# Linear-attention transformer layer with feature-routed mixture-of-experts feed-forward

A Trainium2 kernel in raw Bass, and a series of changes to it. Each change is traced through the code, then its result is given.

The kernel processes 2048 tokens in four steps of 512, with PE, Scalar, Vector and GpSimd working on chunked linear attention, layer norms and routing, while SP stores each token's residual and normalised rows to `rows_d`. GpSimd derives the expert and the place of each token of the first two steps, and 23 slots of 128 tokens then cover the eight experts. For each slot GpSimd gathers rows, Scalar and PE transpose them, PE runs `hidden`, with fp16 high and low parts, and `second_layer`, Scalar and Vector apply the bias and relu, and Vector's `finish` applies the gate and adds the residual before a scatter to the output. Slots alternate between two sets of buffers and PSUM banks chosen by `k`. PE, Scalar and Vector each run their own loop of pairs and a short tail, and counted semaphores such as `pe_w1`, `act_hid`, `dve_hid`, `pe_y2` and `y_free` order the engines.

## The inputs

The reference program's inputs, by name, type and shape:

~~~text
L0_attn_x: float32 [2, 1024, 128]
L0_attn_W_qkv: float32 [384, 128]
L0_attn_W_out: float32 [128, 128]
L0_ffn_W1: float32 [8, 128, 512]
L0_ffn_b1: float32 [8, 512]
L0_ffn_W2: float32 [8, 512, 128]
L0_ffn_b2: float32 [8, 128]
L0_c: float32 [2, 128]
L0_wmod: float32 [128, 768]
~~~

## The kernel

This version passes the check below. Parts that the changes do not touch are left out, as marked.

~~~python
from contextlib import ExitStack
import concourse.bass as bass
from concourse import mybir
F32 = mybir.dt.float32
F16 = mybir.dt.float16
I32 = mybir.dt.int32
ALU = mybir.AluOpType
ACT = mybir.ActivationFunctionType
AX = mybir.AxisListType
P = 128
B, L, E = 2, 1024, 128
HEADS = 16
D = E // HEADS
CHUNK = 32
HALF = 4
HALVES = L // (P * HALF)
STEPS = B * HALVES
TILES = B * L // P
CPT = P // CHUNK
CPH = HALF * CPT
HG = P // CHUNK
GROUPS = HEADS // HG
GW = HG * D + HG
NUM = HG * D
OW = GROUPS * GW
EXPERTS = 8
FF = 512
FC = FF // P
SLOTS = TILES + EXPERTS - 1
PLACES = TILES
NO_PLACE = EXPERTS * PLACES
LN_EPS = 1e-5
SCALE = float(D) ** -0.5
RSQRT_SEED = float(0x5F3759DF)
W = HALF * P
SPREAD = 32.0
def build(nc, x_d, wqkv_d, wout_d, w1_d, b1_d, w2_d, b2_d, c_d, wmod_d, out_d):
    rows_d = nc.dram_tensor("rows_x1_h2", (B * L, 2 * E), F32, kind="Internal").ap()
    with ExitStack() as ctx:
        def sb(name, shape, dtype=F32):
            return ctx.enter_context(nc.sbuf_tensor(name, [P, *shape], dtype))
        def sem(name):
            return ctx.enter_context(nc.semaphore(name))
        ps = ctx.enter_context(nc.psum_tensor("ps", [P, 8, 512], F32))
# ... lines 45 to 80 left out
        den_mask = sb("den_mask", [HG])
        def two(name, shape, dtype=F32):
            return [sb(f"{name}{h}", shape, dtype) for h in range(2)]
        def one(name, shape, dtype=F32):
            return [sb(name, shape, dtype)] * 2
# ... lines 86 to 128 left out
        gate_sgn = a_t[0][:, :].rearrange("p (b k e) -> p b k e", b=B, k=2)
        rt_s = two("rt_s", [2 * HALF])
        rt_t = two("rt_t", [2 * HALF])
        rt_i = two("rt_i", [2 * HALF], I32)
        rt_f = two("rt_f", [2 * HALF])
        rt_m = two("rt_m", [2 * HALF])
        rt_g = sb("rt_g", [TILES])
        rt_r = two("rt_r", [2 * HALF])
        rt_k = two("rt_k", [2 * HALF])
        rt_i2 = sb("rt_i2", [2 * HALF], I32)
        rt_i3 = sb("rt_i3", [2 * HALF], I32)
        onehot = sb("onehot", [TILES, EXPERTS], F16)
        earlier = sb("earlier", [STEPS - 1, EXPERTS], F16)
        rank_sb = sb("rank_sb", [HALF, EXPERTS])
        rank8 = two("rank8", [2 * HALF, EXPERTS])
        oh_place = two("oh_place", [2 * HALF, P], F16)
        oh_token = two("oh_token", [2 * HALF, P], F16)
        table = sb("table", [P])
        table16 = sb("table16", [P], F16)
        total = sb("total", [EXPERTS])
        tot_i = sb("tot_i", [EXPERTS], I32)
        tiles_of = sb("tiles_of", [EXPERTS])
        ends = two("ends", [EXPERTS])
        passed = sb("passed", [SLOTS, EXPERTS])
        weighed = sb("weighed", [SLOTS, EXPERTS])
# ... lines 154 to 164 left out
        dst_i = sb("dst_i", [SLOTS], I32)
        second = sb("second", [SLOTS])
        first = sb("first", [SLOTS])
        got = arena[:, :].rearrange("p (n a e) -> p n a e", n=SLOTS, a=2)
        h_row = two("h_row", [E])
        h_hi = two("h_hi", [P], F16)
        h_lo = two("h_lo", [P], F16)
        w1_now = [flat[:, k * 2 * FF:(k + 1) * 2 * FF].bitcast(F16).rearrange("p (x a f) -> p x a f", x=2, a=2)
                  for k in range(2)]
        hid = [part[0][:, :, :, :].rearrange("p t c o -> p (t c o)")[:, k * 2 * FF:(k + 1) * 2 * FF]
               .rearrange("p (x c t) -> p x c t", x=2, c=FC) for k in range(2)]
        b2_now = kx_all[:, :, :, :, :, :].rearrange("p a h c k m -> p (a h c k m)").bitcast(F32)[:, 0:SLOTS * E] \
            .rearrange("p (n e) -> p n e", n=SLOTS)
        b1_now = sb("b1_now", [SLOTS, 2 * FC])
        y_b = sb("y_b", [E])
        gate_a = sb("gate_a", [E])
        gate_b = sb("gate_b", [E])
        y_g = sb("y_g", [E])
        done = got[:, :, 0, :]
        in_small = sem("in_small")
        in_x0 = sem("in_x0")
        in_x = sem("in_x")
        in_w1 = sem("in_w1")
        in_w2 = sem("in_w2")
        in_b2 = sem("in_b2")
        const = sem("const")
        masks = sem("masks")
        setup_pe = sem("setup_pe")
# ... lines 193 to 241 left out
        dve_run = sem("dve_run")
        pe_total = sem("pe_total")
        dve_pick = sem("dve_pick")
        pe_slots = sem("pe_slots")
        dve_slots = sem("dve_slots")
        rows_out = sem("rows_out")
        gathered_even = sem("gathered_even")
        gathered_odd = sem("gathered_odd")
        gathered = (gathered_even, gathered_odd)
        act_row = sem("act_row")
        pe_hT = sem("pe_hT")
        act_hT = sem("act_hT")
        act_w1hi = sem("act_w1hi")
        pool_w1lo = sem("pool_w1lo")
        act_bias = sem("act_bias")
        dve_w1 = sem("dve_w1")
        dve_hlo = sem("dve_hlo")
        pe_w1 = sem("pe_w1")
        act_hid = sem("act_hid")
        dve_hid = sem("dve_hid")
        pe_y2 = sem("pe_y2")
        y_free = sem("y_free")
        dve_done = sem("dve_done")
        scattered = sem("scattered")
        turns = sem("turns")
        def wait_alone(eng, semaphore, value):
            eng.wait_ge(semaphore, value)
            eng.sem_inc(turns, 1)
        TURNS = range(-1, STEPS + 1)
        def parts_of(u):
            return u + 1 < STEPS, 0 <= u < STEPS, u > 0
        def banks_of(s):
            return (3, 2, 0, 1, 5) if s == 0 else (3, 2, 3, 2, 3)
        block = ctx.enter_context(nc.Block())
        @block.sync
        def _(sp):
            with nc.allow_non_contiguous_dma(reason="rows of experts"):
                sp.dma_start(x_all[:, 0:HALF, :], x_d[0:W, :].rearrange("(t p) e -> p t e", p=P)).then_inc(in_x0, 16)
                sp.dma_start(c_rows[0:B, :], c_d).then_inc(in_small, 16)
                sp.dma_start(wqkv[:, :, :], wqkv_d.rearrange("(g o) e -> o g e", o=P)).then_inc(in_small, 16)
                sp.dma_start(wmod[:, :], wmod_d).then_inc(in_small, 16)
                sp.dma_start(wout[:, :], wout_d).then_inc(in_small, 16)
                sp.dma_start(b1_rows[0:EXPERTS * FC, :], b1_d.rearrange("e (c p) -> (e c) p", p=P)).then_inc(in_small, 16)
                sp.dma_start(x_all[:, HALF:, :], x_d[W:, :].rearrange("(t p) e -> p t e", p=P)).then_inc(in_x, 16)
                sp.dma_start(b2[:, 0:EXPERTS, :], b2_d.rearrange("e d -> (e d)").partition_broadcast(P)
                             .rearrange("p (e d) -> p e d", d=E)).then_inc(in_b2, 16)
                sp.dma_start(b2[:, EXPERTS, :], b2_d[0, :].partition_broadcast(P)).then_inc(in_b2, 16)
                w1_v = w1_d.rearrange("e d f -> d e f")
                w2_v = w2_d.rearrange("e (c p) d -> p e c d", p=P)
                for e in range(EXPERTS):
                    sp.dma_start(w1[:, e, :], w1_v[:, e, :]).then_inc(in_w1, 16)
                    sp.dma_start(w2[:, e, :, :], w2_v[:, e, :, :]).then_inc(in_w2, 16)
                sp.dma_start(w1[:, EXPERTS, :], w1_v[:, 0, :]).then_inc(in_w1, 16)
                sp.dma_start(w2[:, EXPERTS, :, :], w2_v[:, 0, :, :]).then_inc(in_w2, 16)
                for s in range(STEPS):
                    sp.wait_ge(dve_h2, s + 1)
                    if s:
                        sp.wait_ge(rows_out, 16 * s)
                    sp.dma_start(rows_d[s * W:(s + 1) * W, :].rearrange("(t p) c -> p t c", p=P),
                                 rows[s % 2][:, :, :, :].rearrange("p t a e -> p t (a e)")).then_inc(rows_out, 16)
                sp.wait_ge(rows_out, 16 * STEPS)
        @block.gpsimd
        def _(pool):
# ... lines 305 to 307 left out
            g.memset(ones[:, :], 1.0)
            g.memset(causal[:, :], SCALE / SPREAD ** 2)
            imprecise = dict(allow_small_or_imprecise_dtypes=True)
            g.iota(iota_row[:, :], pattern=[[1, P]], base=0, channel_multiplier=0, **imprecise)
# ... lines 312 to 316 left out
            g.iota(col_head[:, :, NUM:GW], pattern=[[HG, GROUPS], [1, HG]], base=0, channel_multiplier=0,
                   **imprecise)
            pool.drain()
            g.affine_select(out=ident[:, :], in_=ident[:, :], compare_op=ALU.not_equal, fill=1.0, base=0,
                            pattern=[[-1, P]], channel_multiplier=1)
# ... lines 322 to 332 left out
            def floor(y, f, i, m):
                g.tensor_copy(i, y)
                pool.drain()
                g.tensor_copy(f, i)
                pool.drain()
                g.tensor_tensor(m, f, y, ALU.subtract)
                pool.drain()
                g.tensor_scalar(m, m, 0.0, None, ALU.is_gt)
                pool.drain()
                g.tensor_tensor(f, f, m, ALU.subtract)
                pool.drain()
            def rest(x, f, divisor, out, m):
                g.tensor_scalar(m, f, -float(divisor), None, ALU.mult)
                pool.drain()
                g.tensor_tensor(out, x, m, ALU.add)
                pool.drain()
            def expert_of(c):
                h2 = rows[c % 2][:, :, 1, :]
                x, t, i, f, m = (buf[0][:, 0:HALF] for buf in (rt_s, rt_t, rt_i, rt_f, rt_m))
                k = rt_g[:, c * HALF:(c + 1) * HALF]
                g.tensor_tensor(x, h2[:, :, 0], h2[:, :, 1], ALU.add)
                pool.drain()
                g.tensor_scalar(k, x, 0.0, 2.0, ALU.is_ge, ALU.mult)
                pool.drain()
                g.tensor_scalar(k, k, -1.0, None, ALU.add)
                pool.drain()
                g.tensor_tensor(t, x, k, ALU.mult)
                pool.drain()
                floor(t, f, i, m)
                g.tensor_tensor(x, f, k, ALU.mult)
                pool.drain()
                g.tensor_scalar(t, x, 1.0 / EXPERTS, None, ALU.mult)
                pool.drain()
                floor(t, f, i, m)
                rest(x, f, EXPERTS, k, m)
                for j in range(HALF):
                    g.tensor_scalar(onehot[:, c * HALF + j, :], iota_row[:, 0:EXPERTS], k[:, j:j + 1], None, ALU.is_equal)
                pool.drain()
                for j in range(HALF):
                    last = g.tensor_tensor(earlier[:, c + 1, :], earlier[:, c if j == 0 else c + 1, :],
                                           onehot[:, c * HALF + j, :], ALU.add)
                    if j < HALF - 1:
                        pool.drain()
                return last
            def place_of(c):
                x, t, i, f, m, k = (buf[0][:, 0:HALF] for buf in (rt_r, rt_t, rt_i, rt_f, rt_m, rt_k))
                tiles, r8 = slice(c * HALF, (c + 1) * HALF), rank8[0][:, 0:HALF, :]
                g.tensor_tensor(r8, rank_sb[:, :, :], onehot[:, tiles, :], ALU.mult)
                pool.drain()
                for n in (EXPERTS // 2, EXPERTS // 4):
                    g.tensor_tensor(r8[:, :, 0:n], r8[:, :, 0:n], r8[:, :, n:2 * n], ALU.add)
                    pool.drain()
                g.tensor_tensor(x, r8[:, :, 0], r8[:, :, 1], ALU.add)
                pool.drain()
                g.tensor_scalar(t, x, 1.0 / P, None, ALU.mult)
                pool.drain()
                floor(t, f, i, m)
                rest(x, f, P, t, m)
                g.tensor_scalar(k, rt_g[:, tiles], float(PLACES), None, ALU.mult)
                pool.drain()
                g.tensor_tensor(k, k, f, ALU.add)
                pool.drain()
                for j in range(HALF):
                    tile = c * HALF + j
                    g.tensor_scalar(oh_place[0][:, j, :], iota_row[:, :], t[:, j:j + 1], None, ALU.is_equal)
                    last = g.tensor_scalar(oh_token[0][:, j, :], iota_row[:, :], k[:, j:j + 1],
                                           token1[:, tile:tile + 1], ALU.is_equal, ALU.mult)
                return last
            def norm_x(s):
                if s >= 2:
                    pool.wait_ge(pe_xT, s - 1)
                for j in range(HALF):
                    t = s * HALF + j
                    last = g.tensor_scalar(xn[s % 2][:, j, :], x_all[:, t, :], mean_var[:, t, 0:1], rstd[:, t:t + 1],
                                           ALU.subtract, ALU.mult)
                last.then_inc(pool_xn, 1)
            pool.wait_ge(in_x, 16)
            pool.wait_ge(dve_stats, 1)
            norm_x(1)
            norm_x(2)
            for c in range(STEPS - 2):
                pool.wait_ge(dve_h2, c + 1)
                expert_of(c).then_inc(pool_oh, 1)
                if c == 0:
                    norm_x(3)
            for c in range(STEPS - 2):
                pool.wait_ge(act_rank, c + 1)
                if c:
                    pool.wait_ge(pe_perm, c)
                place_of(c).then_inc(pool_v, 1)
            pool.wait_ge(act_w1hi, 1)
            g.tensor_scalar(w1[:, :, :], w1[:, :, :], SPREAD, None, ALU.mult)
            pool.drain()
            g.tensor_tensor(w1_parts[:, :, 1, :], w1[:, :, :], w1_parts[:, :, 0, :], ALU.subtract).then_inc(pool_w1lo, 1)
            pool.wait_ge(rows_out, 16 * STEPS)
            pool.wait_ge(dve_slots, 1)
            def gather(n):
                if n >= 2:
                    pool.wait_ge(gathered[n % 2], 16 * (n // 2))
                g.indirect_dma_start(out=got[:, n, :, :].rearrange("p a e -> p (a e)"), out_offset=None,
                                     in_=rows_d, in_offset=bass.IndirectOffsetOnAxis(ap=src_i[:, n:n + 1], axis=0)
                                     ).then_inc(gathered[n % 2], 16)
            ahead = 4
            for n in range(ahead):
                gather(n)
            for n in range(SLOTS):
                if n + ahead < SLOTS:
                    gather(n + ahead)
                pool.wait_ge(dve_done, n + 1)
                g.indirect_dma_start(out=out_d, out_offset=bass.IndirectOffsetOnAxis(ap=dst_i[:, n:n + 1], axis=0),
                                     in_=done[:, n, :], in_offset=None, bounds_check=B * L - 1, oob_is_err=False
                                     ).then_inc(scattered, 16)
            pool.wait_ge(scattered, 16 * SLOTS)
        @block.scalar
        def _(act):
            a = nc.scalar
            act.wait_ge(setup_pe, 1)
            a.activation(silu_tmp[:, :], ps[:, 0, 0:B], ACT.Exp, scale=-1.0)
            a.activation(c_t[:, :], ps[:, 0, 0:B], ACT.Copy).then_inc(setup_act, 1)
            a.activation(w_t[:, :], ps[:, 1, 0:3 * E], ACT.Copy)
            a.activation(wo_t[:, :], ps[:, 2, 0:E], ACT.Copy)
            a.activation(b1[:, 0:EXPERTS * FC], ps[:, 3, 0:EXPERTS * FC], ACT.Copy, scale=SPREAD ** 2)
            a.activation(b1[:, EXPERTS * FC:], ps[:, 3, 0:FC], ACT.Copy, scale=SPREAD ** 2).then_inc(setup_act, 1)
            act.wait_ge(dve_cols, 1)
            def spread_values(s, f):
                act.wait_ge(pe_vx, s * CPT + f + 1)
                a.activation(vx[s % 2][:, 4 * f:4 * f + 4, :, 0:NUM].rearrange("p c g n -> p (c g) n"),
                             ps[:, 2 + f % 2, :].rearrange("p (c n) -> p c n", n=NUM), ACT.Copy).then_inc(act_vx, 1)
            def high_parts(s):
                act.wait_ge(dve_q, s + 1)
                a.activation(q_hi[s % 2][:, :], q_t[s % 2][:, :], ACT.Copy, scale=SPREAD).then_inc(act_qhi, 1)
                act.wait_ge(dve_k, s + 1)
                a.activation(k_hi[s % 2][:, :], k_t[s % 2][:, :], ACT.Copy, scale=SPREAD).then_inc(act_khi, 1)
            for u in TURNS:
                has_a, has_b, has_c = parts_of(u)
                s, h, b = u + 1, (u + 1) % 2, (u + 1) // HALVES
                c = u - 1
                if has_c and has_b:
                    act.wait_ge(pe_aT, c + 1)
                    if c == 0:
                        act.wait_ge(dve_gates, 1)
                    a.activation(a_t[0][:, :], ps[:, 6, :], ACT.Copy).then_inc(act_aT, 1)
                elif has_c:
                    for n in range(2):
                        act.wait_ge(pe_aT, c + 1 + n)
                        a.activation(a_t[0][:, n * 2 * P:(n + 1) * 2 * P], ps[:, 2 - 2 * n, 0:2 * P],
                                     ACT.Copy).then_inc(act_aT, 1)
                if has_a:
                    act.wait_ge(pe_xT, s + 1)
                    bank_q, bank_k, bank_v, *bank_kv = banks_of(s)
                    a.activation(h_t[h][:, :], ps[:, 2, :], ACT.Identity, scale=col_ca1[:, b:b + 1],
                                 bias=col_sa[:, b:b + 1]).then_inc(act_h, 1)
                    act.wait_ge(pe_q, s + 1)
                    if s:
                        act.wait_ge(dve_q, s)
                    a.activation(e_q[h][:, :], ps[:, bank_q, :], ACT.Exp)
                    a.activation(q_t[h][:, :], ps[:, bank_q, :], ACT.Relu).then_inc(act_eq, 1)
                    act.wait_ge(pe_k, s + 1)
                    if s:
                        act.wait_ge(dve_klo, s)
                    a.activation(e_k[h][:, :], ps[:, bank_k, :], ACT.Exp)
                    a.activation(k_t[h][:, :], ps[:, bank_k, :], ACT.Relu).then_inc(act_ek, 1)
                    if s == 0:
                        high_parts(s)
                    act.wait_ge(pe_vT, s + 1)
                    if s == 0:
                        act.wait_ge(masks, 1)
                    else:
                        act.wait_ge(pe_vx, s * CPT)
                    for k in range(HG):
                        last = a.activation(vx_t[h][:, :, k, :], ps[:, bank_v, :].rearrange("p (c m) -> p c m", m=CHUNK),
                                            ACT.Copy, scale=head_mask[:, k:k + 1])
                    last.then_inc(act_vTx, 1)
                    if s:
                        high_parts(s)
                    for n in range(2):
                        kv = ps[:, bank_kv[n], :].rearrange("p (t c) -> p t c", t=2)
                        two_tiles = slice(2 * n, 2 * n + 2)
                        act.wait_ge(pe_kv, 2 * s + n + 1)
                        if s:
                            act.wait_ge(dve_kt, 2 * s - 1 + n)
                        a.activation(e_kt[h][:, two_tiles, :], kv[:, :, 0:P], ACT.Exp)
                        a.activation(k_tok[h][:, two_tiles, :], kv[:, :, 0:P], ACT.Relu)
                        for t in range(2):
                            last = a.activation(v_tok[h][:, 2 * n + t, :, 0:NUM],
                                                kv[:, t, P:].rearrange("p (g c) -> p g c", g=GROUPS), ACT.Copy)
                        last.then_inc(act_vt, 1)
                if u == 3:
                    act.wait_ge(in_w1, 16 * (EXPERTS + 1))
                    act.wait_ge(dve_kt, 2 * STEPS)
                    a.activation(w1_parts[:, :, 0, :], w1[:, :, :], ACT.Copy, scale=SPREAD).then_inc(act_w1hi, 1)
                if u >= 2 and u - 2 < STEPS - 2:
                    act.wait_ge(pe_rank, u - 1)
                    if u > 2:
                        act.wait_ge(pool_v, u - 2)
                    a.activation(rank_sb[:, :, :].rearrange("p t e -> p (t e)"), ps[:, 6, 0:HALF * EXPERTS],
                                 ACT.Copy).then_inc(act_rank, 1)
                if has_a:
                    spread_values(s, 0)
                    spread_values(s, 1)
                    if s:
                        act.wait_ge(dve_klo, s + 1)
                        for k in range(HG):
                            last = a.activation(kx_lo[h][:, :, k, :],
                                                k_lo[h][:, :].rearrange("p (c m) -> p c m", m=CHUNK),
                                                ACT.Copy, scale=head_mask[:, k:k + 1])
                        last.then_inc(act_kx, 1)
                    spread_values(s, 2)
                    spread_values(s, 3)
            def stage_biases(n):
                expert = act.value_load(slot_gm[0:1, bass.ds(n, 1)], min_val=0, max_val=EXPERTS - 1)
                a.activation(b1_now[:, bass.ds(n, 1), :].rearrange("p a c -> p (a c)"),
                             b1[:, bass.ds(expert * FC, 2 * FC)], ACT.Copy)
                a.activation(b2_now[:, bass.ds(n, 1), :].rearrange("p a e -> p (a e)"),
                             b2_pair[:, bass.ds(expert, 1), :].rearrange("p a e -> p (a e)"), ACT.Copy).then_inc(act_bias, 1)
            def row(n, k):
                a.activation(h_row[k][:, :], got[:, bass.ds(n, 1), 1, :].rearrange("p a e -> p (a e)"),
                             ACT.Copy).then_inc(act_row, 1)
            def column(k):
                a.activation(h_hi[k][:, :], ps[:, 6 + k, 0:P], ACT.Copy, scale=SPREAD).then_inc(act_hT, 1)
            def relu_first(n, k):
                for c in range(FC):
                    last = a.activation(hid[k][:, 0, c, :], ps[:, 2 * k, c * P:(c + 1) * P], ACT.Relu,
                                        bias=b1_now[:, bass.ds(n, 1), c])
                last.then_inc(act_hid, 1)
            act.wait_ge(dve_slots, 1)
            act.wait_ge(b2_ready, 1)
            stage_biases(0)
            for n in range(2):
                act.wait_ge(gathered[n], 16)
                row(n, n)
                act.wait_ge(pe_hT, n + 1)
                column(n)
            stage_biases(1)
            act.drain()
            with act.Fori(0, SLOTS // 2 - 1) as i:
                for k in range(2):
                    n = i * 2 + k
                    wait_alone(act, gathered[k], i * 16 + 32)
                    row(n + 2, k)
                    wait_alone(act, pe_w1, n * 2 + 1)
                    relu_first(n, k)
                    stage_biases(n + 2)
                    wait_alone(act, pe_hT, n + 3)
                    wait_alone(act, pe_w1, n * 2 + 2)
                    column(k)
            for n in range(SLOTS - SLOTS % 2 - 2, SLOTS):
                k = n % 2
                if n + 2 < SLOTS:
                    act.wait_ge(gathered[k], 16 * (n // 2 + 2))
                    row(n + 2, k)
                act.wait_ge(pe_w1, 2 * n + 1)
                relu_first(n, k)
                if n + 2 < SLOTS:
                    stage_biases(n + 2)
                    act.wait_ge(pe_hT, n + 3)
                    act.wait_ge(pe_w1, 2 * n + 2)
                    column(k)
        @block.vector
        def _(dve):
            v = nc.vector
            order = dve.drain
            def statistics(src, stats_of, means):
                for j, x in enumerate(src):
                    v.bn_stats(out=stats_of[:, j, :], in_=x)
                order()
                for j in range(len(src)):
                    v.bn_aggr(out=means[:, j, :], in_=stats_of[:, j, :])
                order()
            def root_seed(means, r, x):
                v.tensor_scalar(x, means[:, :, 1], LN_EPS, None, ALU.add)
                order()
                v.tensor_scalar(r.bitcast(I32), x.bitcast(I32), -0.5, RSQRT_SEED, ALU.mult, ALU.add)
                order()
            def root_steps(r, x, steps):
                ra, rb = rs_a[:, 0:x.shape[1]], rs_b[:, 0:x.shape[1]]
                for _ in range(steps):
                    v.scalar_tensor_tensor(ra, r, -0.5, x, ALU.mult, ALU.mult)
                    order()
                    v.tensor_tensor(rb, ra, r, ALU.mult)
                    order()
                    v.scalar_tensor_tensor(r, rb, 1.5, r, ALU.add, ALU.mult)
                    order()
# ... lines 616 to 675 left out
            def mask_attention(s, r):
                dve.wait_ge(pe_qk, GROUPS * s + r + 1)
                if s and r == 0:
                    dve.wait_ge(pe_o, HALF * s)
                v.tensor_tensor(attn[s % 2][:, r, :, :], ps[:, r % 2, :].rearrange("p (c l) -> p c l", l=CHUNK),
                                causal[:, :].unsqueeze(1).broadcast_to([P, CPH, CHUNK]),
                                ALU.mult).then_inc(dve_at, 1)
            def mask_sums(s, j):
                h = s % 2
                dve.wait_ge(pe_ds, HALF * s + j + 1)
                v.tensor_tensor(part[h][:, j, :, :].rearrange("p (a c) o -> p a c o", a=2),
                                ps[:, 4:6, 0:2 * OW].rearrange("p a (c o) -> p a c o", c=2),
                                state_mask[:, :].unsqueeze(1).unsqueeze(1).broadcast_to([P, 2, 2, OW]),
                                ALU.mult).then_inc(dve_sm, 1)
                order()
                before_tile = state[h][:, j, :] if (j or s % HALVES == 0) else state[1 - h][:, HALF, :]
                v.tensor_tensor(state[h][:, j + 1, :], before_tile, part[h][:, j, CPT - 1, :],
                                ALU.add).then_inc(dve_st, 1)
# ... lines 694 to 706 left out
            def scale_x1(c):
                for j in range(HALF):
                    v.scalar_tensor_tensor(xn2[:, j, :], rows[c % 2][:, j, 0, :], mean_var2[:, j, 0:1],
                                           row_cb1[:, c // HALVES, :], ALU.subtract, ALU.mult)
            def make_h2(c):
                for j in range(HALF):
                    last = v.scalar_tensor_tensor(rows[c % 2][:, j, 1, :], xn2[:, j, :], rstd2[:, j:j + 1],
                                                  row_mod[:, c // HALVES, 1, :], ALU.mult, ALU.add)
                last.then_inc(dve_h2, 1)
# ... lines 716 to 901 left out
            v.tensor_scalar(src_f[:, :], tok_f[:, :], -1.0, 0.0, ALU.add, ALU.max)
            v.tensor_scalar(second[:, :], tok_f[:, :], L + 0.5, None, ALU.is_gt)
            v.tensor_scalar(first[:, :], tok_f[:, :], L + 0.5, None, ALU.is_lt)
            order()
            v.tensor_copy(src_i[:, :], src_f[:, :])
            v.tensor_tensor(dst_f[:, :], tok_e[:, :], src_f[:, :], ALU.add)
            order()
            v.tensor_copy(dst_i[:, :], dst_f[:, :]).then_inc(dve_slots, 1)
            order()
            v.memset(den[0][:, :], 0.0).then_inc(y_free, 2)
            def stage_w1(n, k):
                expert = dve.value_load(slot_gm[0:1, bass.ds(n, 1)], min_val=0, max_val=EXPERTS - 1)
                v.tensor_copy(w1_now[k][:, :, :, :], w1_parts[:, bass.ds(expert, 2), :, :]).then_inc(dve_w1, 1)
            def low_part(n, k):
                dve.wait_ge(act_hT, n + 1)
                v.scalar_tensor_tensor(h_lo[k][:, :], ps[:, 6 + k, 0:P], SPREAD, h_hi[k][:, :], ALU.mult,
                                       ALU.subtract).then_inc(dve_hlo, 1)
            def relu_second(n, k):
                dve.wait_ge(act_bias, n + 1)
                dve.wait_ge(pe_w1, n * 2 + 2)
                for c in range(FC):
                    last = v.tensor_scalar(hid[k][:, 1, c, :], ps[:, 2 * k + 1, c * P:(c + 1) * P],
                                           b1_now[:, bass.ds(n, 1), FC + c], 0.0, ALU.add, ALU.max)
                last.then_inc(dve_hid, 1)
            def gate_of(n):
                v.tensor_scalar(gate_a[:, :], gates[:, 1, 1, :], second[:, bass.ds(n, 1)], None, ALU.mult)
                order()
                v.scalar_tensor_tensor(gate_b[:, :], gates[:, 0, 1, :], first[:, bass.ds(n, 1)], gate_a[:, :],
                                       ALU.mult, ALU.add)
            def finish(n, k):
                dve.wait_ge(pe_y2, n + 1)
                v.scalar_tensor_tensor(y_b[:, :], ps[:, 4 + k, 0:E], 1.0 / SPREAD ** 2,
                                       b2_now[:, bass.ds(n, 1), :].rearrange("p a e -> p (a e)"),
                                       ALU.mult, ALU.add).then_inc(y_free, 1)
                order()
                v.tensor_tensor(y_g[:, :], y_b[:, :], gate_b[:, :], ALU.mult)
                order()
                x1 = got[:, bass.ds(n, 1), 0, :].rearrange("p a e -> p (a e)")
                v.tensor_tensor(x1, y_g[:, :], x1, ALU.add).then_inc(dve_done, 1)
            def slot(n, k):
                stage_w1(n + 2, k)
                gate_of(n)
                low_part(n + 2, k)
                relu_second(n + 1, 1 - k)
                finish(n, k)
            dve.wait_ge(pool_w1lo, 1)
            dve.wait_ge(pe_y, STEPS + 1)
            for n in range(2):
                stage_w1(n, n)
                low_part(n, n)
            relu_second(0, 0)
            with dve.Fori(0, SLOTS // 2 - 1) as i:
                slot(i * 2, 0)
                slot(i * 2 + 1, 1)
            for n in range(SLOTS - SLOTS % 2 - 2, SLOTS - 1):
                if n + 2 < SLOTS:
                    slot(n, n % 2)
                else:
                    gate_of(n)
                    relu_second(n + 1, (n + 1) % 2)
                    finish(n, n % 2)
            gate_of(SLOTS - 1)
            finish(SLOTS - 1, 0)
        @block.tensor
        def _(pe):
            def mm(out, lhsT, rhs, start=True, stop=True, **k):
                return nc.tensor.matmul(out, lhsT, rhs, start=start, stop=stop, **k)
            def tr(out, src, n=P):
                return nc.tensor.transpose(out, src, ident[0:n, 0:n])
            pe.wait_ge(const, 1)
            pe.wait_ge(in_small, 80)
            tr(ps[:, 0, 0:B], c_rows[0:B, :], B)
            for k in range(3):
                tr(ps[:, 1, k * P:(k + 1) * P], wqkv[:, k, :])
            tr(ps[:, 2, 0:P], wout[:, :])
            tr(ps[:, 3, 0:EXPERTS * FC], b1_rows[0:EXPERTS * FC, :], EXPERTS * FC).then_inc(setup_pe, 1)
            def chunk_attention(s, r):
                h, i = s % 2, GROUPS * s + r
# ... lines 980 to 996 left out
            def chunk_sums(s, j):
                h = s % 2
                if j == 0:
                    pe.wait_ge(dve_kt, 2 * s + 2)
                if HALF * s + j:
                    pe.wait_ge(dve_sm, HALF * s + j)
                for c in range(CPT):
                    n = (c + 1) * CHUNK
                    last = mm(ps[:, 4 + c // 2, (c % 2) * OW:(c % 2 + 1) * OW], k_tok[h][0:n, j, :],
                              v_tok[h][0:n, j, :, :].rearrange("p g c -> p (g c)"))
                last.then_inc(pe_ds, 1)
            def outputs(s, j):
# ... lines 1009 to 1037 left out
                last.then_inc(pe_o, 1)
            def ranks(bank, first, n, c):
                out = ps[:, bank, 0:n * EXPERTS].rearrange("p (t e) -> p t e", e=EXPERTS)
                mm(out, before[:, :], onehot[:, first:first + n, :], stop=False, skip_group_check=True)
                for j in range(n - 1):
                    mm(out[:, j + 1:, :], ones[:, :],
                       onehot[:, first + j:first + j + 1, :].broadcast_to([P, n - 1 - j, EXPERTS]),
                       start=False, skip_group_check=True)
                mm(out, ones[:, :], earlier[:, c:c + 1, :].broadcast_to([P, n, EXPERTS]),
                   start=False, skip_group_check=True).then_inc(pe_rank, 1)
            def places(bank, k, n):
                for j in range(n):
                    last = mm(ps[:, bank, 0:P], oh_token[k][:, j, :], oh_place[k][:, j, :], start=(j == 0),
                              stop=(j == n - 1))
                last.then_inc(pe_perm, 1)
            def outputs_transposed(s, j):
                pe.wait_ge(dve_ao, HALF * s + j + 1)
                t = tr(ps[:, 2 - 2 * (j // 2), (j % 2) * P:(j % 2 + 1) * P], heads_out[s % 2][:, j, :])
                if j % 2:
                    t.then_inc(pe_aT, 1)
            def spread(s, f):
                if s == 0 and f < 2:
                    pe.wait_ge(act_vTx, 1)
                elif f < 2:
                    pe.wait_ge(act_vt, 2 * s + f + 1)
                else:
                    pe.wait_ge(act_vx, s * CPT + f - 1)
                for i in range(4):
                    last = tr(ps[:, 2 + f % 2, i * P:(i + 1) * P], vx_t[s % 2][:, 4 * f + i, :, :].rearrange("p k m -> p (k m)"))
                last.then_inc(pe_vx, 1)
            def by_token(s, n):
                for t in range(2):
                    j = 2 * n + t
                    last = mm(ps[:, banks_of(s)[3 + n], t * 256:t * 256 + 256], h_t[s % 2][:, j * P:(j + 1) * P], w_t[:, E:])
                last.then_inc(pe_kv, 1)
            for u in TURNS:
# ... lines 1074 to 1152 left out
                if u == 3:
                    pe.wait_ge(pool_v, 1)
                    pe.wait_ge(dve_x1, u)
                    places(7, 0, HALF)
                if u >= 2 and u - 2 < STEPS - 2:
                    pe.wait_ge(pool_oh, u - 1)
                    ranks(6, (u - 2) * HALF, HALF, u - 2)
# ... lines 1160 to 1162 left out
                if has_b:
                    for j in range(HALF):
                        outputs(u, j)
                        if has_a and j < 2:
                            spread(s, 2 + j)
                        if u == STEPS - 1 and j >= 1:
                            outputs_transposed(u, j - 1)
                if u == STEPS - 1:
# ... lines 1171 to 1183 left out
            def row_transposed(k):
                tr(ps[:, 6 + k, 0:P], h_row[k][:, :]).then_inc(pe_hT, 1)
            def hidden(k):
                for x in range(2):
                    for c in range(FC):
                        o, cs = ps[:, 2 * k + x, c * P:(c + 1) * P], slice(c * P, (c + 1) * P)
                        mm(o, w1_now[k][:, x, 0, cs], h_hi[k][:, :], stop=False)
                        mm(o, w1_now[k][:, x, 0, cs], h_lo[k][:, :], start=False, stop=False)
                        last = mm(o, w1_now[k][:, x, 1, cs], h_hi[k][:, :], start=False)
                    last.then_inc(pe_w1, 1)
            def second_layer(k, x, expert):
                for c in range(FC):
                    last = mm(ps[:, 4 + k, 0:E], hid[k][:, x, c, :],
                              w2[:, bass.ds(expert + x, 1), c, :].rearrange("p a e -> p (a e)"),
                              start=(x == 0 and c == 0), stop=(x == 1 and c == FC - 1))
                return last
            pe.wait_ge(in_w2, 16 * (EXPERTS + 1))
            pe.wait_ge(dve_slots, 1)
            for k in range(2):
                pe.wait_ge(act_row, k + 1)
                row_transposed(k)
            pe.wait_ge(dve_w1, 1)
            pe.wait_ge(dve_hlo, 1)
            hidden(0)
            def slot(n, k):
                expert = pe.value_load(slot_gm[0:1, bass.ds(n, 1)], min_val=0, max_val=EXPERTS - 1)
                pe.wait_ge(act_row, n + 3)
                row_transposed(k)
                pe.wait_ge(dve_w1, n + 2)
                pe.wait_ge(dve_hlo, n + 2)
                hidden(1 - k)
                pe.wait_ge(y_free, n + 1)
                pe.wait_ge(act_hid, n + 1)
                second_layer(k, 0, expert)
                pe.wait_ge(dve_hid, n + 1)
                second_layer(k, 1, expert).then_inc(pe_y2, 1)
            with pe.Fori(0, SLOTS // 2 - 1) as i:
                slot(i * 2, 0)
                slot(i * 2 + 1, 1)
            for n in range(SLOTS - SLOTS % 2 - 2, SLOTS):
                k = n % 2
                expert = pe.value_load(slot_gm[0:1, n:n + 1], min_val=0, max_val=EXPERTS - 1)
                if n + 2 < SLOTS:
                    pe.wait_ge(act_row, n + 3)
                    row_transposed(k)
                if n + 1 < SLOTS:
                    pe.wait_ge(dve_w1, n + 2)
                    pe.wait_ge(dve_hlo, n + 2)
                    hidden(1 - k)
                pe.wait_ge(y_free, n + 1)
                pe.wait_ge(act_hid, n + 1)
                second_layer(k, 0, expert)
                pe.wait_ge(dve_hid, n + 1)
                second_layer(k, 1, expert).then_inc(pe_y2, 1)
_INS = ["L0_attn_x", "L0_attn_W_qkv", "L0_attn_W_out", "L0_ffn_W1", "L0_ffn_b1", "L0_ffn_W2", "L0_ffn_b2",
        "L0_c", "L0_wmod"]
def kernel(**inputs):
    import numpy as np
    import concourse.bacc as bacc
    from concourse.bass_utils import run_bass_kernel_spmd
    nc = bacc.Bacc("TRN2", target_bir_lowering=False, num_devices=1)
    arrays, aps = {}, []
    for name in _INS:
        a = np.ascontiguousarray(inputs[name])
        if name == "L0_attn_x":
            a = a.reshape(B * L, E)
        arrays[f"in_{name}"] = a
        aps.append(nc.dram_tensor(f"in_{name}", a.shape, mybir.dt.from_np(a.dtype), kind="ExternalInput").ap())
    out = nc.dram_tensor("out_rows", (B * L, E), F32, kind="ExternalOutput").ap()
# ... lines 1253 to 1256 left out
~~~

## The check

Each version is built for the chip and then run in the instruction-level simulator with its race detector on. The run must end, and the outputs must be finite and agree with the reference within bounds. A version can fail by a data race (a PSUM bank conflict among them), a semaphore race, a deadlock, NaN or inf, wrong values, a read of memory that it has not written, or a refusal by the build. The simulator fills memory that was never written with NaN and refuses most reads of bytes that still belong to an earlier tile.

## Change 1, to the kernel above

~~~diff
--- before.py
+++ after.py
@@ -177,7 +177,7 @@
             .rearrange("p (n e) -> p n e", n=SLOTS)
         b1_now = sb("b1_now", [SLOTS, 2 * FC])
         y_b = sb("y_b", [E])
-        gate_a = sb("gate_a", [E])
+        gate_a = two("gate_a", [E])
         gate_b = sb("gate_b", [E])
         y_g = sb("y_g", [E])
         done = got[:, :, 0, :]
@@ -258,7 +258,9 @@
         dve_hlo = sem("dve_hlo")
         pe_w1 = sem("pe_w1")
         act_hid = sem("act_hid")
+        act_hid2 = sem("act_hid2")
         dve_hid = sem("dve_hid")
+        act_gate = sem("act_gate")
         pe_y2 = sem("pe_y2")
         y_free = sem("y_free")
         dve_done = sem("dve_done")
@@ -555,6 +557,14 @@
                     last = a.activation(hid[k][:, 0, c, :], ps[:, 2 * k, c * P:(c + 1) * P], ACT.Relu,
                                         bias=b1_now[:, bass.ds(n, 1), c])
                 last.then_inc(act_hid, 1)
+            def relu_second(n, k):
+                for c in range(FC // 2, FC):
+                    last = a.activation(hid[k][:, 1, c, :], ps[:, 2 * k + 1, c * P:(c + 1) * P], ACT.Relu,
+                                        bias=b1_now[:, bass.ds(n, 1), FC + c])
+                last.then_inc(act_hid2, 1)
+            def gate_second(n, k):
+                a.activation(gate_a[k][:, :], gates[:, 1, 1, :], ACT.Copy, scale=second[:, bass.ds(n, 1)]
+                             ).then_inc(act_gate, 1)
             act.wait_ge(dve_slots, 1)
             act.wait_ge(b2_ready, 1)
             stage_biases(0)
@@ -572,9 +582,11 @@
                     row(n + 2, k)
                     wait_alone(act, pe_w1, n * 2 + 1)
                     relu_first(n, k)
+                    wait_alone(act, pe_w1, n * 2 + 2)
+                    relu_second(n, k)
+                    gate_second(n, k)
                     stage_biases(n + 2)
                     wait_alone(act, pe_hT, n + 3)
-                    wait_alone(act, pe_w1, n * 2 + 2)
                     column(k)
             for n in range(SLOTS - SLOTS % 2 - 2, SLOTS):
                 k = n % 2
@@ -583,10 +595,12 @@
                     row(n + 2, k)
                 act.wait_ge(pe_w1, 2 * n + 1)
                 relu_first(n, k)
+                act.wait_ge(pe_w1, 2 * n + 2)
+                relu_second(n, k)
+                gate_second(n, k)
                 if n + 2 < SLOTS:
                     stage_biases(n + 2)
                     act.wait_ge(pe_hT, n + 3)
-                    act.wait_ge(pe_w1, 2 * n + 2)
                     column(k)
         @block.vector
         def _(dve):
@@ -919,14 +933,13 @@
             def relu_second(n, k):
                 dve.wait_ge(act_bias, n + 1)
                 dve.wait_ge(pe_w1, n * 2 + 2)
-                for c in range(FC):
+                for c in range(FC // 2):
                     last = v.tensor_scalar(hid[k][:, 1, c, :], ps[:, 2 * k + 1, c * P:(c + 1) * P],
                                            b1_now[:, bass.ds(n, 1), FC + c], 0.0, ALU.add, ALU.max)
                 last.then_inc(dve_hid, 1)
-            def gate_of(n):
-                v.tensor_scalar(gate_a[:, :], gates[:, 1, 1, :], second[:, bass.ds(n, 1)], None, ALU.mult)
-                order()
-                v.scalar_tensor_tensor(gate_b[:, :], gates[:, 0, 1, :], first[:, bass.ds(n, 1)], gate_a[:, :],
+            def gate_of(n, k):
+                dve.wait_ge(act_gate, n + 1)
+                v.scalar_tensor_tensor(gate_b[:, :], gates[:, 0, 1, :], first[:, bass.ds(n, 1)], gate_a[k][:, :],
                                        ALU.mult, ALU.add)
             def finish(n, k):
                 dve.wait_ge(pe_y2, n + 1)
@@ -940,7 +953,7 @@
                 v.tensor_tensor(x1, y_g[:, :], x1, ALU.add).then_inc(dve_done, 1)
             def slot(n, k):
                 stage_w1(n + 2, k)
-                gate_of(n)
+                gate_of(n, k)
                 low_part(n + 2, k)
                 relu_second(n + 1, 1 - k)
                 finish(n, k)
@@ -957,10 +970,10 @@
                 if n + 2 < SLOTS:
                     slot(n, n % 2)
                 else:
-                    gate_of(n)
+                    gate_of(n, n % 2)
                     relu_second(n + 1, (n + 1) % 2)
                     finish(n, n % 2)
-            gate_of(SLOTS - 1)
+            gate_of(SLOTS - 1, 0)
             finish(SLOTS - 1, 0)
         @block.tensor
         def _(pe):
@@ -1216,6 +1229,7 @@
                 pe.wait_ge(act_hid, n + 1)
                 second_layer(k, 0, expert)
                 pe.wait_ge(dve_hid, n + 1)
+                pe.wait_ge(act_hid2, n + 1)
                 second_layer(k, 1, expert).then_inc(pe_y2, 1)
             with pe.Fori(0, SLOTS // 2 - 1) as i:
                 slot(i * 2, 0)
@@ -1234,6 +1248,7 @@
                 pe.wait_ge(act_hid, n + 1)
                 second_layer(k, 0, expert)
                 pe.wait_ge(dve_hid, n + 1)
+                pe.wait_ge(act_hid2, n + 1)
                 second_layer(k, 1, expert).then_inc(pe_y2, 1)
 _INS = ["L0_attn_x", "L0_attn_W_qkv", "L0_attn_W_out", "L0_ffn_W1", "L0_ffn_b1", "L0_ffn_W2", "L0_ffn_b2",
         "L0_c", "L0_wmod"]
~~~

The change gives the upper half of `relu_second`'s chunks and the `gate_a` product to the Scalar block, with two `gate_a` buffers and semaphores `act_hid2` and `act_gate`. Two things are to be checked: whether `gate_second` rewrites `gate_a[k]` only after `gate_of` has read its previous value, and whether the two `relu_second` functions may read bank `2 * k + 1` of `ps` with no order between them.

`gate_second(n, k)` follows a wait for `pe_w1` >= 2n + 2, so PE has finished `hidden(k)` for slot n. PE began that only after `dve_hlo` >= n + 1, the count that `low_part(n, k)` supplies. Vector issues `low_part(n, k)` in `slot(n - 2, k)`, behind `gate_of(n - 2, k)`, and the Trainium skill's PSUM page calls VectorE's queue strict FIFO. Slots 0 and 1 have no earlier value. `gate_a[k]` is therefore rewritten only after its reader.

In slot 0, `hidden(0)` fills bank 1 and brings `pe_w1` to 2. Vector's `relu_second(0, 0)` waits for `act_bias` >= 1 and `pe_w1` >= 2, then reads columns 0 to 255 of that bank. Scalar's waits for `pe_w1` >= 2 and reads columns 256 to 511. Both span 128 partitions, and the waits on `dve_hid` and `act_hid2` are PE's.

The columns are disjoint, but the same page says that two engines on one bank and quadrant collide, reads against reads included. One count releases both readers, so their accesses to bank 1 are unordered, and on a chip colliding reads return wrong data.

Verdict: it fails with a data race.

Result: the version failed with a data race.

~~~text
PsumBankConflict: PSUM bank conflict (core 0): Activation READ(ps) and the earlier DVE READ(ps) both use PSUM bank 1, partitions 0-31, and nothing orders them: the earlier instruction is DVE instruction #407 and engine Activation is only synchronized with DVE instructions through #403. Two engines may not access one 2048-byte PSUM bank within the same 32-partition quadrant at the same time, reads included and whether or not their bytes overlap (here partitions 0-127 on DVE and 0-127 on Activation): the bank is one single-ported RAM per partition and the hardware does not arbitrate. On trn2 the NEFF runs to completion and NRT reports TRAINIUM_NC_ERROR_TYPE_PSUM_COLLISION (NRT_EXEC_COMPLETED_WITH_ERR, code 1004), a colliding read can return corrupted data and a colliding Activation or DVE write is mostly dropped; measured for every pairing of a PE write, an Activation read or write and a DVE read or write in one block, clean across quadrants and across banks. Order the two with a semaphore wait, or put them on different banks. (neuron-cc's scheduler fences such pairs, in a pass concourse does not run; Tile serializes the accesses to each PSUM bank.)
[cut]
~~~

## Change 2, to the kernel above

This one passes the check and is taken as given; a later change starts from it.

~~~diff
--- before.py
+++ after.py
@@ -258,7 +258,9 @@
         dve_hlo = sem("dve_hlo")
         pe_w1 = sem("pe_w1")
         act_hid = sem("act_hid")
+        act_hid2 = sem("act_hid2")
         dve_hid = sem("dve_hid")
+        act_gate = sem("act_gate")
         pe_y2 = sem("pe_y2")
         y_free = sem("y_free")
         dve_done = sem("dve_done")
@@ -555,6 +557,15 @@
                     last = a.activation(hid[k][:, 0, c, :], ps[:, 2 * k, c * P:(c + 1) * P], ACT.Relu,
                                         bias=b1_now[:, bass.ds(n, 1), c])
                 last.then_inc(act_hid, 1)
+            def relu_second(n):
+                for c in range(FC):
+                    last = a.activation(hid[0][:, 1, c, :], ps[:, 1, c * P:(c + 1) * P], ACT.Relu,
+                                        bias=b1_now[:, bass.ds(n, 1), FC + c])
+                last.then_inc(act_hid2, 1)
+            def gate_second(n, k):
+                act.wait_ge(y_free, n + 1)
+                a.activation(gate_a[k][:, :], gates[:, 1, 1, :], ACT.Copy, scale=second[:, bass.ds(n, 1)]
+                             ).then_inc(act_gate, 1)
             act.wait_ge(dve_slots, 1)
             act.wait_ge(b2_ready, 1)
             stage_biases(0)
~~~

## Change 3, on top of change 2

~~~diff
--- before.py
+++ after.py
@@ -177,7 +177,7 @@
             .rearrange("p (n e) -> p n e", n=SLOTS)
         b1_now = sb("b1_now", [SLOTS, 2 * FC])
         y_b = sb("y_b", [E])
-        gate_a = sb("gate_a", [E])
+        gate_a = two("gate_a", [E])
         gate_b = sb("gate_b", [E])
         y_g = sb("y_g", [E])
         done = got[:, :, 0, :]
@@ -584,9 +584,12 @@
                     wait_alone(act, pe_w1, n * 2 + 1)
                     relu_first(n, k)
                     stage_biases(n + 2)
+                    wait_alone(act, pe_w1, n * 2 + 2)
+                    if k == 0:
+                        relu_second(n)
                     wait_alone(act, pe_hT, n + 3)
-                    wait_alone(act, pe_w1, n * 2 + 2)
                     column(k)
+                    gate_second(n, k)
             for n in range(SLOTS - SLOTS % 2 - 2, SLOTS):
                 k = n % 2
                 if n + 2 < SLOTS:
@@ -594,11 +597,14 @@
                     row(n + 2, k)
                 act.wait_ge(pe_w1, 2 * n + 1)
                 relu_first(n, k)
+                act.wait_ge(pe_w1, 2 * n + 2)
+                if k == 0:
+                    relu_second(n)
                 if n + 2 < SLOTS:
                     stage_biases(n + 2)
                     act.wait_ge(pe_hT, n + 3)
-                    act.wait_ge(pe_w1, 2 * n + 2)
                     column(k)
+                gate_second(n, k)
         @block.vector
         def _(dve):
             v = nc.vector
@@ -927,19 +933,17 @@
                 dve.wait_ge(act_hT, n + 1)
                 v.scalar_tensor_tensor(h_lo[k][:, :], ps[:, 6 + k, 0:P], SPREAD, h_hi[k][:, :], ALU.mult,
                                        ALU.subtract).then_inc(dve_hlo, 1)
-            def relu_second(n, k):
+            def relu_second(n):
                 dve.wait_ge(act_bias, n + 1)
                 dve.wait_ge(pe_w1, n * 2 + 2)
                 for c in range(FC):
-                    last = v.tensor_scalar(hid[k][:, 1, c, :], ps[:, 2 * k + 1, c * P:(c + 1) * P],
+                    last = v.tensor_scalar(hid[1][:, 1, c, :], ps[:, 3, c * P:(c + 1) * P],
                                            b1_now[:, bass.ds(n, 1), FC + c], 0.0, ALU.add, ALU.max)
                 last.then_inc(dve_hid, 1)
-            def gate_of(n):
-                v.tensor_scalar(gate_a[:, :], gates[:, 1, 1, :], second[:, bass.ds(n, 1)], None, ALU.mult)
-                order()
-                v.scalar_tensor_tensor(gate_b[:, :], gates[:, 0, 1, :], first[:, bass.ds(n, 1)], gate_a[:, :],
+            def finish(n, k):
+                dve.wait_ge(act_gate, n + 1)
+                v.scalar_tensor_tensor(gate_b[:, :], gates[:, 0, 1, :], first[:, bass.ds(n, 1)], gate_a[k][:, :],
                                        ALU.mult, ALU.add)
-            def finish(n, k):
                 dve.wait_ge(pe_y2, n + 1)
                 v.scalar_tensor_tensor(y_b[:, :], ps[:, 4 + k, 0:E], 1.0 / SPREAD ** 2,
                                        b2_now[:, bass.ds(n, 1), :].rearrange("p a e -> p (a e)"),
@@ -950,29 +954,28 @@
                 x1 = got[:, bass.ds(n, 1), 0, :].rearrange("p a e -> p (a e)")
                 v.tensor_tensor(x1, y_g[:, :], x1, ALU.add).then_inc(dve_done, 1)
             def slot(n, k):
+                dve.wait_ge(pe_w1, n * 2 + 2)
                 stage_w1(n + 2, k)
-                gate_of(n)
                 low_part(n + 2, k)
-                relu_second(n + 1, 1 - k)
+                if k == 0:
+                    relu_second(n + 1)
                 finish(n, k)
             dve.wait_ge(pool_w1lo, 1)
             dve.wait_ge(pe_y, STEPS + 1)
             for n in range(2):
                 stage_w1(n, n)
                 low_part(n, n)
-            relu_second(0, 0)
             with dve.Fori(0, SLOTS // 2 - 1) as i:
                 slot(i * 2, 0)
                 slot(i * 2 + 1, 1)
-            for n in range(SLOTS - SLOTS % 2 - 2, SLOTS - 1):
+            for n in range(SLOTS - SLOTS % 2 - 2, SLOTS):
+                k = n % 2
                 if n + 2 < SLOTS:
-                    slot(n, n % 2)
+                    slot(n, k)
                 else:
-                    gate_of(n)
-                    relu_second(n + 1, (n + 1) % 2)
-                    finish(n, n % 2)
-            gate_of(SLOTS - 1)
-            finish(SLOTS - 1, 0)
+                    if k == 0 and n + 1 < SLOTS:
+                        relu_second(n + 1)
+                    finish(n, k)
         @block.tensor
         def _(pe):
             def mm(out, lhsT, rhs, start=True, stop=True, **k):
@@ -1216,7 +1219,7 @@
             pe.wait_ge(dve_w1, 1)
             pe.wait_ge(dve_hlo, 1)
             hidden(0)
-            def slot(n, k):
+            def slot(n, k, pair):
                 expert = pe.value_load(slot_gm[0:1, bass.ds(n, 1)], min_val=0, max_val=EXPERTS - 1)
                 pe.wait_ge(act_row, n + 3)
                 row_transposed(k)
@@ -1226,11 +1229,11 @@
                 pe.wait_ge(y_free, n + 1)
                 pe.wait_ge(act_hid, n + 1)
                 second_layer(k, 0, expert)
-                pe.wait_ge(dve_hid, n + 1)
+                pe.wait_ge(dve_hid if k else act_hid2, pair + 1)
                 second_layer(k, 1, expert).then_inc(pe_y2, 1)
             with pe.Fori(0, SLOTS // 2 - 1) as i:
-                slot(i * 2, 0)
-                slot(i * 2 + 1, 1)
+                slot(i * 2, 0, i)
+                slot(i * 2 + 1, 1, i)
             for n in range(SLOTS - SLOTS % 2 - 2, SLOTS):
                 k = n % 2
                 expert = pe.value_load(slot_gm[0:1, n:n + 1], min_val=0, max_val=EXPERTS - 1)
@@ -1244,7 +1247,7 @@
                 pe.wait_ge(y_free, n + 1)
                 pe.wait_ge(act_hid, n + 1)
                 second_layer(k, 0, expert)
-                pe.wait_ge(dve_hid, n + 1)
+                pe.wait_ge(dve_hid if k else act_hid2, n // 2 + 1)
                 second_layer(k, 1, expert).then_inc(pe_y2, 1)
 _INS = ["L0_attn_x", "L0_attn_W_qkv", "L0_attn_W_out", "L0_ffn_W1", "L0_ffn_b1", "L0_ffn_W2", "L0_ffn_b2",
         "L0_c", "L0_wmod"]
~~~

The change gives even slots' `relu_second` to Scalar and odd slots' to Vector, moves the `gate_a` product to Scalar, and folds `gate_of` into `finish`. Two things are to be checked: whether the per-pair counts of `act_hid2` and `dve_hid` match a finished `hid[k][:, 1]` for every slot, and whether the `y_free` wait in `gate_second` protects `gate_a[k]` until `finish(n - 2, k)` has read it.

Scalar's `relu_second(n)` runs under `if k == 0`: even slots 0 to 18 in ten trips, then 20 and 22, so `act_hid2` gets 12 increments and number p + 1 is slot 2p. Vector's `slot` calls `relu_second(n + 1)` for even n from 0 to 20, so `dve_hid` gets 11 and number p + 1 is slot 2p + 1. PE waits `pair + 1` or `n // 2 + 1`, ending at 12 for slot 22 and 11 for slot 21. Scalar reads bank 1, Vector bank 3. Each count means a written `hid[k][:, 1]`.

`y_free` gets 2 from the memset and 1 from each `finish`, on its `y_b` instruction. `y_free` >= n + 1 thus means that `finish(n - 2, k)` reached `y_b`; slots 0 and 1 pass on the memset. The read of `gate_a[k]` stands ahead of `y_b` on VectorE's queue, strict FIFO by the Trainium skill's PSUM page, so it precedes the rewrite. That `finish` waits for `act_gate` >= n - 1 and `pe_y2` >= n - 1, and nothing that it or the waits ahead of it in `slot(n - 2, k)` need from Scalar comes later than Scalar's pass for slot n - 2, so no circle forms.

`slot` opens with `dve.wait_ge(pe_w1, n * 2 + 2)`, so `stage_w1(n + 2, k)` overwrites `w1_now[k]` after slot n's matmuls.

Verdict: it passes the check.

Result: the version passed the check.

## Change 4, on top of change 3

~~~diff
--- before.py
+++ after.py
@@ -251,6 +251,7 @@
         act_row = sem("act_row")
         pe_hT = sem("pe_hT")
         act_hT = sem("act_hT")
+        pool_w1 = sem("pool_w1")
         act_w1hi = sem("act_w1hi")
         pool_w1lo = sem("pool_w1lo")
         act_bias = sem("act_bias")
@@ -412,6 +413,8 @@
             pool.wait_ge(dve_stats, 1)
             norm_x(1)
             norm_x(2)
+            pool.wait_ge(in_w1, 16 * (EXPERTS + 1))
+            g.tensor_scalar(w1[:, :, :], w1[:, :, :], SPREAD, None, ALU.mult).then_inc(pool_w1, 1)
             for c in range(STEPS - 2):
                 pool.wait_ge(dve_h2, c + 1)
                 expert_of(c).then_inc(pool_oh, 1)
@@ -423,8 +426,6 @@
                     pool.wait_ge(pe_perm, c)
                 place_of(c).then_inc(pool_v, 1)
             pool.wait_ge(act_w1hi, 1)
-            g.tensor_scalar(w1[:, :, :], w1[:, :, :], SPREAD, None, ALU.mult)
-            pool.drain()
             g.tensor_tensor(w1_parts[:, :, 1, :], w1[:, :, :], w1_parts[:, :, 0, :], ALU.subtract).then_inc(pool_w1lo, 1)
             pool.wait_ge(rows_out, 16 * STEPS)
             pool.wait_ge(dve_slots, 1)
@@ -520,9 +521,9 @@
                                                 kv[:, t, P:].rearrange("p (g c) -> p g c", g=GROUPS), ACT.Copy)
                         last.then_inc(act_vt, 1)
                 if u == 3:
-                    act.wait_ge(in_w1, 16 * (EXPERTS + 1))
+                    act.wait_ge(pool_w1, 1)
                     act.wait_ge(dve_kt, 2 * STEPS)
-                    a.activation(w1_parts[:, :, 0, :], w1[:, :, :], ACT.Copy, scale=SPREAD).then_inc(act_w1hi, 1)
+                    a.activation(w1_parts[:, :, 0, :], w1[:, :, :], ACT.Copy).then_inc(act_w1hi, 1)
                 if u >= 2 and u - 2 < STEPS - 2:
                     act.wait_ge(pe_rank, u - 1)
                     if u > 2:
@@ -965,10 +966,12 @@
             for n in range(2):
                 stage_w1(n, n)
                 low_part(n, n)
-            with dve.Fori(0, SLOTS // 2 - 1) as i:
-                slot(i * 2, 0)
-                slot(i * 2 + 1, 1)
-            for n in range(SLOTS - SLOTS % 2 - 2, SLOTS):
+            unrolled = 4
+            turns_full = (SLOTS - 2) // unrolled
+            with dve.Fori(0, turns_full) as i:
+                for m in range(unrolled):
+                    slot(i * unrolled + m, m % 2)
+            for n in range(turns_full * unrolled, SLOTS):
                 k = n % 2
                 if n + 2 < SLOTS:
                     slot(n, k)
~~~

The change moves GpSimd's in-place scaling of `w1` ahead of the Scalar copy into `w1_parts`, signalled by `pool_w1`, and unrolls Vector's slot loop by four. Two things are to be checked: whether the loads, the scaling and both later reads of `w1` are ordered by `in_w1`, `pool_w1` and `act_w1hi`, and whether loop and tail run each slot once with the right `k`.

SP issues nine `w1` loads, each adding 16 to `in_w1`, before its first wait. GpSimd waits for `16 * (EXPERTS + 1)` = 144, the full sum, so every load has landed, and the wait rests on SP's loads alone. The scaling instruction itself increments `pool_w1`, and the Trainium skill's GPSIMD page says that completion means the data is in SBUF. Scalar waits for `pool_w1` >= 1, then copies `w1` into `w1_parts[:, :, 0, :]` and raises `act_w1hi`. GpSimd's subtract waits for `act_w1hi`, so it follows both. Scalar's copy drops `scale=SPREAD` because `w1` already carries the factor: it is applied once, and both parts see the same values.

`turns_full` is (23 - 2) // 4 = 5, so the loop runs `i * unrolled + m` = 0 to 19. As 4 is even, `m % 2` equals n % 2. The tail covers 20 to 22: `slot(20, 0)` stages slot 22 and calls `relu_second(21)`, then `finish(21, 1)` and `finish(22, 0)` close. Each slot finishes once with its own `k`, and `dve_hid` still gets 11 increments for the odd slots 1 to 21.

Verdict: it passes the check.

Result: the version passed the check.
